# Macaron block: slot mixture-of-experts, causal rotary attention, the same mixture again

A Trainium2 kernel in Tile, and a series of changes to it. Each change is traced through the code, then its result is given.

The kernel calls `ffn(0, ...)`, then `attention`, then `ffn(1, True)` over sixteen batches whose tiles sit in sixteen `resident` slots that successive tensors of a batch reuse. Inside `ffn`, a dispatch loop gathers tokens into slots, `experts` streams three weight tiles per expert through eleven buffers, and `combine` spreads the slot outputs back over the tokens. TensorE instructions run in the order written, while VectorE and ScalarE evacuate PSUM and share the softmaxes and masks with GpSimd. Pools open and close as a stack, apart from `attw`, which stands on the right side, so the buffers of one phase take over the space of the phase before it. Dependencies between a tile's writers and readers, together with the slot counts of each tag, order the engines and the DMA loads.

## The inputs

The reference program's inputs, by name, type and shape:

~~~text
L0_attn_x: float32 [16, 512, 256]
L0_attn_Wq: float32 [256, 1024]
L0_attn_bq: float32 [1024]
L0_attn_Wkv: float32 [256, 2048]
L0_attn_bkv: float32 [2048]
L0_attn_Wo: float32 [1024, 256]
L0_attn_bo: float32 [256]
L0_ffn_slot_query: float32 [1, 16, 256]
L0_ffn_d_Wq: float32 [256, 256]
L0_ffn_d_Wk: float32 [256, 256]
L0_ffn_d_Wv: float32 [256, 256]
L0_ffn_d_Wo: float32 [256, 256]
L0_ffn_d_bq: float32 [256]
L0_ffn_d_bk: float32 [256]
L0_ffn_d_bv: float32 [256]
L0_ffn_d_bo: float32 [256]
L0_ffn_c_Wq: float32 [256, 256]
L0_ffn_c_Wk: float32 [256, 256]
L0_ffn_c_Wv: float32 [256, 256]
L0_ffn_c_Wo: float32 [256, 256]
L0_ffn_c_bq: float32 [256]
L0_ffn_c_bk: float32 [256]
L0_ffn_c_bv: float32 [256]
L0_ffn_c_bo: float32 [256]
L0_ffn_e_ln_g: float32 [16, 256]
L0_ffn_e_ln_b: float32 [16, 256]
L0_ffn_e_W1: float32 [16, 256, 1024]
L0_ffn_e_b1: float32 [16, 1024]
L0_ffn_e_Wg: float32 [16, 256, 1024]
L0_ffn_e_bg: float32 [16, 1024]
L0_ffn_e_W2: float32 [16, 1024, 256]
L0_ffn_e_b2: float32 [16, 256]
~~~

## The kernel

This version passes the check below.

~~~python
import math
from contextlib import ExitStack
import concourse.bass as bass
import concourse.tile as tile
from concourse import mybir
from concourse.masks import make_identity
from concourse._compat import with_exitstack
F32 = mybir.dt.float32
AF = mybir.ActivationFunctionType
ALU = mybir.AluOpType
AX = mybir.AxisListType
PSUM = bass.MemoryType.PSUM
P = 128
NB, S, D = 16, 512, 256
NT = S // P
NC = D // P
GB = 4
PB = 2
FH, DH = 16, 16
NS = 16
F = 1024
NF = F // P
NQ = 4
QW = F // NQ
NL = QW // P
R = P // NQ
EW = NC * F
EARLY, BUFS = 7, 11
AH, DQ = 16, 64
HG = 4
NHG = AH // HG
EPS = 1e-5
NEG = -1.0e30
BIG = 3.0e38
R_CBQ, R_CBK, R_CBV, R_B2, R_BQ, R_BK, R_BV, R_ALL = 0, 2, 4, 6, 38, 46, 54, 62
@with_exitstack
def macaron_kernel(ctx: ExitStack, tc: tile.TileContext, a: dict, out: bass.AP):
    nc = tc.nc
    ctx.enter_context(tc.manual_schedule(engines={mybir.EngineType.PE}))
    const = ctx.enter_context(tc.tile_pool(name="const", bufs=1))
    resident = ctx.enter_context(tc.tile_pool(name="resident", bufs=1))
    small = ctx.enter_context(tc.tile_pool(name="small", bufs=4))
    psum = ctx.enter_context(tc.tile_pool(name="psum", bufs=8, space=PSUM))
    def ps(name):
        return psum.tile([P, 512], F32, tag="b", name=name, bufs=8)
    def place(b, name):
        return resident.tile([P, NT * D], F32, tag=f"r{b}", name=f"{name}{b}")
    def by_token(t):
        return t.rearrange("p (t d) -> p t d", t=NT)
    def by_width(t):
        return t.rearrange("p (c s) -> p c s", c=NC)
    xin = a["attn_x"].rearrange("b (t p) d -> b p t d", p=P)
    xout = out.rearrange("b (t p) d -> b p t d", p=P)
    xs = [by_token(place(b, "x")) for b in range(NB)]
    def chunks(t, src, eng):
        eng.dma_start(t, src.rearrange("(c p) f -> p c f", p=P))
        return t
    ident = const.tile([P, P], F32, tag="ident", name="ident")
    make_identity(nc, ident)
    eps = const.tile([P, 1], F32, tag="eps", name="eps")
    nc.gpsimd.memset(eps, EPS)
    own = const.tile([P, P // DH], F32, tag="own", name="own")
    nc.gpsimd.memset(own, 1.0)
    nc.gpsimd.affine_select(out=own, in_=own, compare_op=ALU.is_ge, fill=0.0, base=0,
                            pattern=[[-DH, P // DH]], channel_multiplier=1)
    nc.gpsimd.affine_select(out=own, in_=own, compare_op=ALU.is_ge, fill=0.0, base=DH - 1,
                            pattern=[[DH, P // DH]], channel_multiplier=-1)
    own4 = const.tile([P, P // DH // 2], F32, tag="own4", name="own4")
    nc.vector.tensor_reduce(own4, own.rearrange("p (g h) -> p h g", g=2), AX.X, ALU.add)
    dcol = const.tile([P, 3 * NC], F32, tag="dcol", name="dcol")
    qk = const.tile([P, NC, FH * NS], F32, tag="qk", name="qk")
    sbias = const.tile([P, NC], F32, tag="sbias", name="sbias")
    bcol = const.tile([P, R_ALL], F32, tag="bcol", name="bcol")
    b1g = const.tile([P, 2, NS, NF], F32, tag="b1g", name="b1g")
    with tc.tile_pool(name="setup", bufs=1) as su:
        for t in range(NT):
            nc.sync.dma_start(xs[0][:, t, :], xin[0][:, t, :])
        sq = su.tile([NS, D], F32, tag="sq", name="sq")
        nc.scalar.dma_start(sq, a["slot_query"][0])
        d_wq = chunks(su.tile([P, NC, D], F32, tag="d_wq", name="d_wq"), a["d_Wq"], nc.sync)
        d_wk = chunks(su.tile([P, NC, D], F32, tag="d_wk", name="d_wk"), a["d_Wk"], nc.sync)
        drow = su.tile([3 * NC, P], F32, tag="drow", name="drow")
        for r, nm in enumerate(("d_bq", "d_bk", "d_bv")):
            nc.scalar.dma_start(drow[r * NC:(r + 1) * NC, :], a[nm].rearrange("(c p) -> c p", p=P))
        for b in range(1, NB):
            nc.sync.dma_start(xs[b], xin[b])
        pt = ps("p_sqT")
        for c in range(NC):
            nc.tensor.transpose(pt[:, c * NS:(c + 1) * NS], sq[:, c * P:(c + 1) * P], ident[:NS, :NS])
        nc.tensor.transpose(pt[:, 2 * NS:2 * NS + 3 * NC], drow, ident[:3 * NC, :3 * NC])
        sqT = su.tile([P, NC, NS], F32, tag="sqT", name="sqT")
        nc.vector.tensor_copy(sqT.rearrange("p c q -> p (c q)"), pt[:, :NC * NS])
        nc.vector.tensor_copy(dcol, pt[:, 2 * NS:2 * NS + 3 * NC])
        d_wkT = su.tile([P, NC, D], F32, tag="d_wkT", name="d_wkT")
        pw = ps("p_wkT")
        for c in range(NC):
            for k in range(NC):
                nc.tensor.transpose(pw[:, c * D + k * P:c * D + (k + 1) * P], d_wk[:, k, c * P:(c + 1) * P], ident)
        nc.scalar.copy(d_wkT.rearrange("p c d -> p (c d)"), pw)
        qT = su.tile([P, NC, NS], F32, tag="qT", name="qT")
        qbd = su.tile([P, NC, P], F32, tag="qbd", name="qbd")
        pq = ps("p_q")
        for c in range(NC):
            for k in range(NC):
                nc.tensor.matmul(pq[:, c * NS:(c + 1) * NS], d_wq[:, k, c * P:(c + 1) * P], sqT[:, k, :],
                                 start=(k == 0), stop=(k == NC - 1))
            nc.vector.tensor_scalar(qT[:, c, :], pq[:, c * NS:(c + 1) * NS], dcol[:, c:c + 1],
                                    1.0 / math.sqrt(DH), ALU.add, ALU.mult)
            nc.vector.tensor_tensor(
                qbd[:, c, :].rearrange("p (h q) -> p h q", q=NS),
                qT[:, c, :].unsqueeze(1).to_broadcast([P, P // DH, NS]),
                own.unsqueeze(2).to_broadcast([P, P // DH, NS]), ALU.mult)
        pk = ps("p_qk")
        for k in range(NC):
            for c in range(NC):
                nc.tensor.matmul(pk[:, k * FH * NS + c * P:k * FH * NS + (c + 1) * P],
                                 d_wkT[:, c, k * P:(k + 1) * P], qbd[:, c, :], start=True, stop=True)
        nc.vector.tensor_copy(qk.rearrange("p k q -> p (k q)"), pk)
        pb = ps("p_sb")
        for c in range(NC):
            nc.tensor.matmul(pb[:, c:c + 1], qbd[:, c, :], dcol[:, NC + c:NC + c + 1], start=True, stop=True)
        nc.vector.tensor_copy(sbias, pb[:, :NC])
    causal = const.tile([P, S], F32, tag="causal", name="causal")
    nc.gpsimd.memset(causal, 0.0)
    nc.gpsimd.affine_select(out=causal, in_=causal, compare_op=ALU.is_ge, fill=NEG, base=S - P,
                            pattern=[[-1, S]], channel_multiplier=1)
    def more_constants(su):
        brow = su.tile([R_ALL, P], F32, tag="brow", name="brow", bufs=1)
        for r, nm in ((R_CBQ, "c_bq"), (R_CBK, "c_bk"), (R_CBV, "c_bv")):
            nc.sync.dma_start(brow[r:r + NC, :], a[nm].rearrange("(c p) -> c p", p=P))
        nc.sync.dma_start(brow[R_B2:R_B2 + NS * NC, :], a["e_b2"].rearrange("e (c p) -> (e c) p", p=P))
        for r, src in ((R_BQ, a["attn_bq"]), (R_BK, a["attn_bkv"][0:AH * DQ])):
            for u in range(2):
                nc.sync.dma_start(
                    brow[r + u * NHG:r + (u + 1) * NHG, :].rearrange("g (j i) -> g j i", j=HG),
                    src.rearrange("(g j u i) -> g u j i", g=NHG, j=HG, u=2)[:, u])
        nc.sync.dma_start(brow[R_BV:R_ALL, :], a["attn_bkv"][AH * DQ:].rearrange("(c p) -> c p", p=P))
        brs = []
        for k, nm in enumerate(("e_b1", "e_bg")):
            br = su.tile([NS * NQ, QW], F32, tag=f"br{k}", name=f"br{k}", bufs=1)
            nc.sync.dma_start(br, a[nm].rearrange("e (q i) -> (e q) i", q=NQ))
            brs.append(br)
        def pieces():
            pt = ps("p_bcol")
            nc.tensor.transpose(pt[:, :R_ALL], brow, ident[:R_ALL, :R_ALL])
            nc.vector.tensor_copy(bcol, pt[:, :R_ALL])
            pt = ps("p_b1g")
            n = NS * NQ
            for k, br in enumerate(brs):
                for l in range(NL):
                    i = k * NL + l
                    nc.tensor.transpose(pt[:, i * n:(i + 1) * n], br.rearrange("r (p l) -> r l p", l=NL)[:, l],
                                        ident[:n, :n])
                    nc.vector.tensor_copy(b1g[:, k].rearrange("p e (l q) -> p l e q", l=NL)[:, l],
                                          pt[:, i * n:(i + 1) * n].rearrange("p (e q) -> p e q", q=NQ))
        return pieces
    mvs, rstds = {}, {}
    def token_stats(b, t):
        g = b // PB
        if b % PB == 0 and t == 0:
            mvs[g] = small.tile([P, PB * NT, 2], F32, tag=f"mv{g}", name=f"mv{g}", bufs=2)
        st = small.tile([P, 6], F32, tag="bnst", name=f"bnst{b}_{t}")
        nc.vector.bn_stats(st, xs[b][:, t, :])
        nc.vector.bn_aggr(mvs[g][:, (b % PB) * NT + t, :], st)
    def inverse_std(dst, var, n, name):
        std = small.tile([P, n], F32, tag=f"std{n}", name=f"std_{name}")
        nc.scalar.activation(std, var, AF.Sqrt, bias=eps)
        nc.vector.reciprocal(dst, std)
    def pair_stats(g):
        for b in range(g * PB, (g + 1) * PB):
            for t in range(NT):
                token_stats(b, t)
    def pair_rstd(g, parts=1):
        rstds[g] = small.tile([P, PB * NT], F32, tag=f"rstd{g}", name=f"rstd{g}", bufs=1)
        n = PB * NT // parts
        for i in range(parts):
            inverse_std(rstds[g][:, i * n:(i + 1) * n], mvs[g][:, i * n:(i + 1) * n, 1], n, f"g{g}_{i}")
    def normalized(pool, b, bufs):
        h = pool.tile([P, NT, D], F32, tag="h", name=f"h{b}", bufs=bufs)
        for t in range(NT):
            i = (b % PB) * NT + t
            nc.vector.tensor_scalar(h[:, t, :], xs[b][:, t, :], mvs[b // PB][:, i, 0:1],
                                    rstds[b // PB][:, i:i + 1], ALU.subtract, ALU.mult)
        return h
    def width_first(h, b, hT, c):
        pt = ps(f"p_hT{b}_{c}")
        for t in range(NT):
            nc.tensor.transpose(pt[:, t * P:(t + 1) * P], h[:, t, c * P:(c + 1) * P], ident)
        if c == 0:
            nc.scalar.copy(hT[:, c, :], pt)
        else:
            nc.vector.tensor_copy(hT[:, c, :], pt)
    def ffn(n, last, ahead=None, then=None):
        with ExitStack() as es:
            fs = es.enter_context(tc.tile_pool(name=f"ffn{n}", bufs=1))
            kT = fs.tile([P, NC, NB, NS], F32, tag="kT", name="kT")
            vT = fs.tile([P, NC, NB, NS], F32, tag="vT", name="vT")
            c_wo = fs.tile([P, NC, D], F32, tag="c_wo", name="c_wo")
            cbo = fs.tile([P, D], F32, tag="cbo", name="cbo")
            hTs = {}
            with tc.tile_pool(name=f"early{n}", bufs=1) as ew, tc.tile_pool(name=f"slots{n}", bufs=1) as ss:
                w = {nm: ss.tile([P, NC, D], F32, tag=nm, name=nm) for nm in ("c_Wk", "c_Wv", "c_Wq", "d_Wo")}
                d_wv = ss.tile([P, 2, D], F32, tag="o", name="d_wv")
                wvm = ss.tile([P, 2, NC, D], F32, tag="wvm", name="wvm")
                nc.scalar.dma_start(d_wv, a["d_Wv"].rearrange("(c p) f -> p c f", p=P))
                nc.gpsimd.memset(wvm, 0.0)
                for par in range(2):
                    for c in range(NC):
                        nc.gpsimd.tensor_copy(
                            wvm[:, par, c].rearrange("p (g two d) -> p g two d", two=2, d=DH)[:, :, par],
                            d_wv[:, c].rearrange("p (g two d) -> p g two d", two=2, d=DH)[:, :, par])
                rows = {}
                for nm, src in (("sqbo", a["slot_query"][0].unsqueeze(0).to_broadcast([P // NS, NS, D])),
                                ("dbo", a["d_bo"].partition_broadcast(P)),
                                ("ln_g", a["e_ln_g"].unsqueeze(0).to_broadcast([P // NS, NS, D])),
                                ("ln_b", a["e_ln_b"].unsqueeze(0).to_broadcast([P // NS, NS, D]))):
                    rows[nm] = ss.tile([P, D], F32, tag=nm, name=nm)
                    nc.sync.dma_start(rows[nm], src)
                for nm in w:
                    nc.sync.dma_start(w[nm], a[nm].rearrange("(c p) f -> p c f", p=P))
                nc.sync.dma_start(c_wo, a["c_Wo"].rearrange("(c p) f -> p c f", p=P))
                nc.sync.dma_start(cbo, a["c_bo"].partition_broadcast(P))
                nc.vector.tensor_scalar_mul(cbo, cbo, 0.5 / FH)
                nc.vector.tensor_tensor(rows["sqbo"], rows["sqbo"], rows["dbo"], ALU.add)
                load = Experts(ew)
                slots_and_experts(n, ss, load, w, wvm, rows, hTs, kT, vT)
            if ahead is not None:
                ahead()
            with tc.tile_pool(name=f"comb{n}", bufs=2) as cp:
                combine(n, cp, hTs, kT, vT, c_wo, cbo, last)
                if then is not None:
                    then()
    class Experts:
        def __init__(self, early):
            self.early, self.late, self.tiles, self.n = early, None, {}, 0
        def more(self, count=1):
            for _ in range(count):
                i, self.n = self.n, self.n + 1
                if i >= 3 * NS:
                    return
                e, k = divmod(i, 3)
                at = i if i < EARLY else i % BUFS
                pool = self.early if at < EARLY else self.late
                t = pool.tile([P, EW], F32, tag=f"w{at}", name=f"w{e}_{k}")
                src = a[("e_W1", "e_Wg", "e_W2")[k]][e]
                if k < 2:
                    nc.sync.dma_start(t, src.rearrange("(p c) f -> p (c f)", c=NC))
                    self.tiles[i] = t.rearrange("p (c f) -> p c f", c=NC)
                else:
                    nc.sync.dma_start(t.rearrange("p (q r) -> p q r", q=NQ),
                                      src.rearrange("(q p l) d -> p q (l d)", q=NQ, l=NL))
                    self.tiles[i] = t.rearrange("p (q l d) -> p q l d", q=NQ, l=NL)
        def of(self, e, k):
            while self.n <= 3 * e + k:
                self.more()
            return self.tiles[3 * e + k]
    def slots_and_experts(n, ss, load, w, wvm, rows, hTs, kT, vT):
        moT = ss.tile([P, NC, NB * NS], F32, tag="moT", name="moT")
        o = ss.tile([P, 2, D], F32, tag="o", name="o")
        oT = ss.tile([P, NC, NS, NB], F32, tag="oT", name="oT")
        hET = ss.tile([P, NC, NS + 1, NB], F32, tag="hET", name="hET")
        nc.gpsimd.memset(hET[:, :, NS, :], 0.0)
        def half_of_slots(m):
            po = ps(f"p_o{m}")
            for c in range(NC):
                nc.tensor.matmul(po[:, :D], moT[:, c, m * P:(m + 1) * P], w["d_Wo"][:, c, :],
                                 start=(c == 0), stop=(c == NC - 1))
            om = o[:, m, :]
            nc.vector.tensor_tensor(om, po[:, :D], rows["sqbo"], ALU.add)
            st = small.tile([P, 6], F32, tag="bnst", name=f"bnstE{m}")
            mv = small.tile([P, 2], F32, tag="mvE", name=f"mvE{m}")
            rs = small.tile([P, 1], F32, tag="rsE", name=f"rsE{m}")
            nc.vector.bn_stats(st, om)
            nc.vector.bn_aggr(mv, st)
            inverse_std(rs, mv[:, 1:2], 1, f"e{m}")
            hE = ss.tile([P, D], F32, tag="hE", name=f"hE{m}")
            nc.vector.tensor_scalar(hE, om, mv[:, 0:1], rs, ALU.subtract, ALU.mult)
            nc.vector.tensor_tensor(hE, hE, rows["ln_g"], ALU.mult)
            nc.vector.tensor_tensor(hE, hE, rows["ln_b"], ALU.add)
            def turned():
                pt = ps(f"p_oT{m}")
                for c in range(NC):
                    nc.tensor.transpose(pt[:, c * P:(c + 1) * P], om[:, c * P:(c + 1) * P], ident)
                for c in range(NC):
                    nc.tensor.transpose(pt[:, (NC + c) * P:(NC + c + 1) * P],
                                        hE.rearrange("p (i c) -> p c i", c=NC)[:, c], ident)
                nb = P // NS
                for c in range(NC):
                    nc.vector.tensor_copy(
                        hET[:, c, :NS, m * nb:(m + 1) * nb].rearrange("p e b -> p b e"),
                        pt[:, (NC + c) * P:(NC + c + 1) * P].rearrange("p (b e) -> p b e", e=NS))
                for c in range(NC):
                    b2 = bcol[:, R_B2:R_B2 + NS * NC].rearrange("p (e c) -> p c e", c=NC)[:, c]
                    nc.vector.tensor_tensor(
                        oT[:, c, :, m * nb:(m + 1) * nb].rearrange("p e b -> p b e"),
                        pt[:, c * P:(c + 1) * P].rearrange("p (b e) -> p b e", e=NS),
                        b2.unsqueeze(1).to_broadcast([P, nb, NS]), ALU.add)
            return turned
        def queries(b):
            pqs = []
            for c in range(NC):
                pq = ps(f"p_cq{b}_{c}")
                for k in range(NC):
                    nc.tensor.matmul(pq, w["c_Wq"][:, k, c * P:(c + 1) * P], hTs[b][:, k, :],
                                     start=(k == 0), stop=(k == NC - 1))
                pqs.append(pq)
            qT = by_width(place(b, f"cq{n}_"))
            for c in range(NC):
                bias = bcol[:, R_CBQ + c:R_CBQ + c + 1]
                if c == 0:
                    nc.scalar.activation(qT[:, c, :], pqs[c], AF.Identity, bias=bias)
                else:
                    nc.vector.tensor_scalar(qT[:, c, :], pqs[c], bias, 1.0, ALU.add, ALU.mult)
            hTs[b] = qT
        with tc.tile_pool(name=f"disp{n}", bufs=2) as dp:
            hs, ats, zT = {}, {}, None
            constants = more_constants(dp) if n == 0 else None
            tail = None
            load.more(EARLY)
            def norm(b):
                if b >= NB:
                    return
                if b % PB == 0:
                    pair_rstd(b // PB, PB if n == 0 and b == 0 else 1)
                hs[b] = normalized(dp, b, 4)
                if n == 0 and b % PB == 0 and b + PB < NB:
                    pair_stats(b // PB + 1)
            if n == 0:
                pair_stats(0)
            norm(0)
            norm(1)
            for i in range(NB + 2):
                if i < NB:
                    hTs[i] = by_width(place(i, f"hT{n}_"))
                    for c in range(NC):
                        width_first(hs[i], i, hTs[i], c)
                if i > 2:
                    atT = weights_transposed(dp, i - 2, ats.pop(i - 2))
                if 0 <= i - 1 < NB:
                    ats[i - 1] = slot_weights(dp, i - 1, hTs[i - 1])
                if i == 2:
                    atT = weights_transposed(dp, 0, ats.pop(0))
                if i == 5 and n == 0:
                    constants()
                if i > 0:
                    norm(i + 1)
                if i >= 2:
                    b = i - 2
                    if b % GB == 0:
                        if b > 0:
                            gathered(b // GB - 1, zT, moT, wvm)
                        zT = dp.tile([P, NC, FH, GB, NS], F32, tag="zT", name=f"zT{b}", bufs=1)
                    slot_sums(b, zT, hs.pop(b), atT)
                    if b == NB // 2:
                        tail = half_of_slots(0)
                    if b == NB // 2 + 1:
                        tail()
            queries(0)
            gathered(NB // GB - 1, zT, moT, wvm)
            queries(1)
            tail = half_of_slots(1)
        with tc.tile_pool(name=f"late{n}", bufs=1) as lw, tc.tile_pool(name=f"exp{n}", bufs=2) as ep:
            load.late = lw
            load.more(BUFS - EARLY)
            queries(2)
            queries(3)
            tail()
            experts(ep, load, w, hET, oT, kT, vT, [lambda b=b: queries(b) for b in range(4, NB)])
    def slot_weights(dp, b, hT):
        at = dp.tile([P, NC, S], F32, tag="at", name=f"at{b}")
        rsum = small.tile([P, NC], F32, tag="rsum", name=f"rsum{b}")
        mx = small.tile([P, NC], F32, tag="nmx", name=f"nmx{b}")
        for c in range(NC):
            psc = ps(f"p_ds{b}_{c}")
            for k in range(NC):
                nc.tensor.matmul(psc, qk[:, k, c * P:(c + 1) * P], hT[:, k, :], start=(k == 0), stop=(k == NC - 1))
            nc.vector.tensor_reduce(mx[:, c:c + 1], psc, AX.X, ALU.max)
            nc.gpsimd.tensor_tensor(mx[:, c:c + 1], mx[:, c:c + 1], sbias[:, c:c + 1], ALU.add)
            nc.gpsimd.tensor_tensor(mx[:, c:c + 1], sbias[:, c:c + 1], mx[:, c:c + 1], ALU.subtract)
            nc.scalar.activation(at[:, c, :], psc, AF.Exp, bias=mx[:, c:c + 1], accum_out=rsum[:, c:c + 1])
        rinv = small.tile([P, NC], F32, tag="rinv", name=f"rinv{b}")
        nc.vector.reciprocal(rinv, rsum)
        for c in range(NC):
            nc.gpsimd.tensor_scalar(at[:, c, :], at[:, c, :], rinv[:, c:c + 1], 1.0, ALU.mult, ALU.mult)
        return at
    def weights_transposed(dp, b, at):
        atT = dp.tile([P, NT, FH * NS], F32, tag="atT", name=f"atT{b}", bufs=1)
        for t0 in range(0, NT, 2):
            pt = ps(f"p_atT{b}_{t0}")
            for t in range(2):
                for c in range(NC):
                    nc.tensor.transpose(pt[:, t * 256 + c * P:t * 256 + (c + 1) * P],
                                        at[:, c, (t0 + t) * P:(t0 + t + 1) * P], ident)
            dst = atT[:, t0:t0 + 2, :].rearrange("p t q -> p (t q)")
            if t0 == 0:
                nc.scalar.copy(dst, pt)
            else:
                nc.vector.tensor_copy(dst, pt)
        return atT
    def slot_sums(b, zT, h, atT):
        pz = ps(f"p_z{b}")
        for c in range(NC):
            for t in range(NT):
                nc.tensor.matmul(pz[:, c * 256:(c + 1) * 256], h[:, t, c * P:(c + 1) * P], atT[:, t, :],
                                 start=(t == 0), stop=(t == NT - 1))
        nc.vector.tensor_copy(zT[:, :, :, b % GB, :], pz.rearrange("p (c h q) -> p c h q", c=NC, h=FH))
    def gathered(g, zT, moT, wvm):
        w = GB * NS
        pm = ps(f"p_mo{g}")
        for m in range(NC):
            for par in range(2):
                for c in range(NC):
                    for q in range(NQ):
                        h = m * (FH // 2) + q * 2 + par
                        nc.tensor.matmul(pm[q * R:(q + 1) * R, m * w:(m + 1) * w],
                                         wvm[:, par, c, m * P + q * R:m * P + (q + 1) * R],
                                         zT[:, c, h].rearrange("p b q -> p (b q)"),
                                         start=(par == 0 and c == 0), stop=(par == 1 and c == NC - 1))
        for m in range(NC):
            nc.vector.tensor_scalar(moT[:, m, g * w:(g + 1) * w], pm[:, m * w:(m + 1) * w],
                                    dcol[:, 2 * NC + m:2 * NC + m + 1], 1.0, ALU.add, ALU.mult)
    def experts(ep, load, w, hET, oT, kT, vT, fillers):
        o2T = ep.tile([P, NC, NS, NB], F32, tag="o2T", name="o2T", bufs=1)
        ugs = []
        for i in range(2):
            ug = ep.tile([P, NL, NQ, R], F32, tag=f"ug{i}", name=f"ug{i}", bufs=1)
            nc.gpsimd.memset(ug, 0.0)
            ugs.append(ug)
        pus, raws, ys = {}, {}, {}
        def hidden(e, k):
            if k == 0:
                pus[e] = ps(f"p_u{e}")
            wk = load.of(e, k)
            for c in range(NC):
                for q in range(NQ):
                    nc.tensor.matmul(pus[e][q * R:(q + 1) * R, k * QW:(k + 1) * QW],
                                     hET[:, c, e:e + 2, :].rearrange("p e b -> p (e b)"),
                                     wk[:, c, q * QW:(q + 1) * QW], start=(c == 0), stop=(c == NC - 1))
            if k == 1:
                raws[e] = ep.tile([P, 2, P, NL], F32, tag="raw", name=f"raw{e}")
                nc.scalar.copy(raws[e].rearrange("p k i l -> p (k i l)"), pus.pop(e))
        def gate(e):
            raw = raws.pop(e)
            pt = ps(f"p_raw{e}")
            for k in range(2):
                for l in range(NL):
                    i = k * NL + l
                    nc.tensor.transpose(pt[:, i * P:(i + 1) * P], raw[:, k, :, l], ident)
            u = ep.tile([P, 2, NF, NB], F32, tag="u", name=f"u{e}")
            nc.vector.tensor_tensor(u, pt.rearrange("p (k f r) -> p k f r", k=2, f=NF)[:, :, :, :NB],
                                    b1g[:, :, e, :].unsqueeze(3).to_broadcast([P, 2, NF, NB]), ALU.add)
            nc.scalar.activation(u, u, AF.Silu)
            nc.vector.tensor_tensor(ugs[e % 2].rearrange("p l q r -> p (l q) r")[:, :, :NB], u[:, 0], u[:, 1],
                                    ALU.mult)
        def back(e):
            w2 = load.of(e, 2)
            py = ps(f"p_y{e}")
            for l in range(NL):
                for q in range(NQ):
                    nc.tensor.matmul(py[q * R:(q + 1) * R, :D], ugs[e % 2][:, l, q, :], w2[:, q, l, :],
                                     start=(l == 0), stop=(l == NL - 1))
            ys[e] = ep.tile([P, D], F32, tag="y", name=f"y{e}")
            nc.scalar.copy(ys[e], py[:, :D])
        def onto_slots(e):
            y = ys.pop(e)
            pf = ps(f"p_f{e}")
            for c in range(NC):
                nc.tensor.transpose(pf[:, c * P:(c + 1) * P], y[:, c * P:(c + 1) * P], ident)
            to = o2T[:, :, e, :]
            nc.vector.tensor_reduce(to, pf[:, :NC * P].rearrange("p (c q r) -> p c r q", c=NC, q=NQ)[:, :, :NB, :],
                                    AX.X, ALU.add)
            nc.vector.tensor_tensor(to, to, oT[:, :, e, :], ALU.add)
        def keys_values(e0, ne):
            for dst, wm, r, s in ((kT, w["c_Wk"], R_CBK, 1.0 / math.sqrt(DH)), (vT, w["c_Wv"], R_CBV, 1.0)):
                pk = ps(f"p_kv{r}_{e0}")
                for c in range(NC):
                    at = pk[:, c * ne * NB:(c + 1) * ne * NB]
                    for k in range(NC):
                        nc.tensor.matmul(at, wm[:, k, c * P:(c + 1) * P],
                                         o2T[:, k, e0:e0 + ne].rearrange("p e b -> p (e b)"),
                                         start=(k == 0), stop=(k == NC - 1))
                    nc.vector.tensor_scalar(dst[:, c, :, e0:e0 + ne].rearrange("p b e -> p e b"),
                                            at.rearrange("p (e b) -> p e b", b=NB),
                                            bcol[:, r + c:r + c + 1], s, ALU.add, ALU.mult)
        for e in range(NS + 3):
            if e < NS:
                hidden(e, 0)
                hidden(e, 1)
            if 0 <= e - 2 < NS:
                back(e - 2)
            if 0 <= e - 1 < NS:
                gate(e - 1)
            if 0 <= e - 3 < NS:
                onto_slots(e - 3)
            if (2 <= e < 11 or e >= NS) and fillers:
                fillers.pop(0)()
            if 0 <= e - 3 < NS and (e - 3) % 4 == 3:
                keys_values(e - 6, 4)
            load.more(3)
        for one in fillers:
            one()
    def combine(n, cp, qTs, kT, vT, c_wo, cbo, last):
        xl, vws, ats, atTs, src = {}, {}, {}, {}, xout if n else xin
        def of_slots(b):
            bds = []
            for nm, t, mask in (("kbd", kT, own4), ("vbd", vT, own)):
                n = mask.shape[1]
                bd = cp.tile([P, NC, n * NS], F32, tag=nm, name=f"{nm}{b}")
                nc.gpsimd.tensor_tensor(
                    bd.rearrange("p c (h e) -> p c h e", e=NS),
                    t[:, :, b, :].unsqueeze(2).to_broadcast([P, NC, n, NS]),
                    mask.unsqueeze(1).unsqueeze(3).to_broadcast([P, NC, n, NS]), ALU.mult)
                bds.append(bd)
            return bds
        def values(b, vbd):
            vws[b] = cp.tile([P, NC, D], F32, tag="vw", name=f"vw{b}", bufs=4)
            pc = ps(f"p_vw{b}")
            for c in range(NC):
                nc.tensor.matmul(pc[:, c * D:(c + 1) * D], vbd[:, c, :], c_wo[:, c, :], start=True, stop=True)
            nc.vector.scalar_tensor_tensor(vws[b], pc.rearrange("p (c d) -> p c d", c=NC), 0.5,
                                           cbo.unsqueeze(1).to_broadcast([P, NC, D]), ALU.mult, ALU.add)
        def weigh(b, kbd):
            H4 = P // DH // 2
            pss = [ps(f"p_cs{b}_{g}") for g in range(2)]
            for t in range(NT):
                for c in range(NC):
                    for g in range(2):
                        rows = slice(g * P // 2, (g + 1) * P // 2)
                        at = (t * NC + c) * H4 * NS
                        nc.tensor.matmul(pss[g][:, at:at + H4 * NS], qTs[b][rows, c, t * P:(t + 1) * P],
                                         kbd[rows, c, :], start=True, stop=True)
            ng = NT * NC * H4
            at = cp.tile([P, NT * NC, 2, H4, NS], F32, tag="cat", name=f"cat{b}", bufs=4)
            for g in range(2):
                sc = pss[g].rearrange("p (g e) -> p g e", e=NS)
                mx = small.tile([P, ng], F32, tag="mx", name=f"mx{b}_{g}")
                nc.vector.tensor_reduce(mx, sc, AX.X, ALU.max)
                nc.vector.tensor_tensor(
                    at[:, :, g], pss[g].rearrange("p (x h e) -> p x h e", h=H4, e=NS),
                    mx.rearrange("p (x h) -> p x h", h=H4).unsqueeze(3).to_broadcast([P, NT * NC, H4, NS]),
                    ALU.subtract)
            flat = at.rearrange("p x g h e -> p (x g h e)")
            grouped = at.rearrange("p x g h e -> p (x g h) e")
            nc.scalar.activation(flat, flat, AF.Exp)
            sm = small.tile([P, 2 * ng], F32, tag="sm", name=f"sm{b}")
            nc.vector.tensor_reduce(sm, grouped, AX.X, ALU.add)
            nc.vector.reciprocal(sm, sm)
            for i in range(2):
                part = slice(i * ng, (i + 1) * ng)
                nc.gpsimd.tensor_tensor(grouped[:, part], grouped[:, part],
                                        sm[:, part].unsqueeze(2).to_broadcast([P, ng, NS]), ALU.mult)
            ats[b] = flat
        def turned(j):
            b, t0 = divmod(j, NT // 2)
            at = ats[b][:, t0 * 512:(t0 + 1) * 512]
            atTs[j] = cp.tile([P, NC, 2 * P], F32, tag="catT", name=f"catT{j}")
            pt = ps(f"p_catT{j}")
            for c in range(NC):
                for t in range(2):
                    nc.tensor.transpose(pt[:, c * 256 + t * P:c * 256 + (t + 1) * P],
                                        at[:, t * 256 + c * P:t * 256 + (c + 1) * P], ident)
            nc.scalar.copy(atTs[j].rearrange("p c q -> p (c q)"), pt)
        def onto_tokens(j):
            b, t0 = divmod(j, NT // 2)
            atT = atTs.pop(j)
            py = ps(f"p_cy{j}")
            for t in range(2):
                for c in range(NC):
                    nc.tensor.matmul(py[:, t * D:(t + 1) * D], atT[:, c, t * P:(t + 1) * P], vws[b][:, c, :],
                                     start=(c == 0), stop=(c == NC - 1))
            if t0 == 0:
                xs[b] = by_token(place(b, f"x{n + 1}_"))
            xt = xs[b][:, 2 * t0:2 * t0 + 2, :]
            nc.vector.tensor_tensor(xt, py.rearrange("p (t d) -> p t d", t=2), xl[b][:, 2 * t0:2 * t0 + 2, :],
                                    ALU.add)
            if last:
                nc.sync.dma_start(xout[b][:, 2 * t0:2 * t0 + 2, :], xt)
        def fetch(b):
            if b < NB:
                xl[b] = cp.tile([P, NT, D], F32, tag="xl", name=f"xl{n}_{b}", bufs=4)
                nc.sync.dma_start(xl[b], src[b])
        kbd, vbd = of_slots(0)
        for b in range(3):
            fetch(b)
        for b in range(NB + 2):
            if b < NB:
                weigh(b, kbd)
            if b >= 2:
                turned(2 * b - 4)
            if b < NB:
                values(b, vbd)
                if b + 1 < NB:
                    kbd, vbd = of_slots(b + 1)
                fetch(b + 3)
            if b >= 2:
                turned(2 * b - 3)
                onto_tokens(2 * b - 4)
                onto_tokens(2 * b - 3)
    def attention_weights(aw):
        wq = aw.tile([P, NC, AH * DQ], F32, tag="wq", name="wq")
        wk = aw.tile([P, NC, AH * DQ], F32, tag="wk", name="wk")
        wv = aw.tile([P, NC, AH * DQ], F32, tag="wv", name="wv")
        wo = aw.tile([P, AH * DQ // P, D], F32, tag="wo", name="wo")
        cos = aw.tile([P, S], F32, tag="cos", name="cos")
        sin = aw.tile([P, S], F32, tag="sin", name="sin")
        for t, src in ((wq, a["attn_Wq"]), (wk, a["attn_Wkv"][:, 0:AH * DQ])):
            cols = src.rearrange("(c p) (g j u i) -> c g u p j i", p=P, g=NHG, j=HG, u=2)
            for hg in range(NHG):
                for c in range(NC):
                    for u in range(2):
                        at = (hg * 2 + u) * P
                        nc.sync.dma_start(t[:, c, at:at + P].rearrange("p (j i) -> p j i", j=HG),
                                          cols[c, hg, u])
        nc.sync.dma_start(wv, a["attn_Wkv"][:, AH * DQ:].rearrange("(c p) f -> p c f", p=P))
        nc.sync.dma_start(cos, a["cos"])
        nc.sync.dma_start(sin, a["sin"])
        nc.sync.dma_start(wo, a["attn_Wo"].rearrange("(c p) d -> p c d", p=P))
        row = aw.tile([P, D], F32, tag="row", name="row")
        nc.sync.dma_start(row, a["attn_bo"].partition_broadcast(P))
        return wq, wk, wv, wo, cos, sin, row
    def attention(wq, wk, wv, wo, cos, sin, row):
        with tc.tile_pool(name="att", bufs=2) as ap:
            hTs, hs = {}, {}
            def enter(b):
                if b % PB == 0 and b > 0:
                    pair_rstd(b // PB)
                if b % PB == PB - 1 and b + 1 < NB:
                    pair_stats((b + 1) // PB)
                hs[b] = normalized(ap, b, 1)
                for t in range(NT):
                    nc.gpsimd.tensor_tensor(xs[b][:, t, :], xs[b][:, t, :], row, ALU.add)
            def width(b):
                if b >= NB:
                    return []
                enter(b)
                hTs[b] = ap.tile([P, NC, S], F32, tag="hT", name=f"ahT{b}")
                return [lambda c=c: width_first(hs[b], b, hTs[b], c) for c in range(NC)]
            def rotated(b, hg, nm, w, r):
                prods = {}
                def half(u):
                    pq = ps(f"p_{nm}{b}_{hg}_{u}")
                    for k in range(NC):
                        nc.tensor.matmul(pq, w[:, k, (hg * 2 + u) * P:(hg * 2 + u + 1) * P], hTs[b][:, k, :],
                                         start=(k == 0), stop=(k == NC - 1))
                    bias = bcol[:, r + u * NHG + hg:r + u * NHG + hg + 1]
                    for i, tab in ((0, cos), (1, sin)) if u == 0 else ((2, sin), (3, cos)):
                        m = ap.tile([P, S], F32, tag=f"rope{i}", name=f"rope{nm}{b}_{hg}_{i}", bufs=2 - i // 2)
                        nc.vector.scalar_tensor_tensor(m, pq, bias, tab, ALU.add, ALU.mult)
                        prods[i] = m
                dst = ap.tile([P, HG // 2, S], F32, tag=f"{nm}T", name=f"{nm}T{b}_{hg}")
                def second():
                    half(1)
                    nc.gpsimd.tensor_tensor(prods[0], prods[0], prods[2], ALU.subtract)
                    nc.gpsimd.tensor_tensor(prods[1], prods[1], prods[3], ALU.add)
                    for j in range(HG):
                        for u in range(2):
                            p0 = (j % 2) * DQ + u * (DQ // 2)
                            nc.sync.dma_start(dst[p0:p0 + DQ // 2, j // 2, :],
                                              prods[u][j * 32:(j + 1) * 32, :])
                return dst, [lambda: half(0), second]
            def values(b, hg):
                v = ap.tile([P, NT, HG * DQ], F32, tag="v", name=f"v{b}_{hg}")
                def two(t0):
                    pv = ps(f"p_v{b}_{hg}_{t0}")
                    for t in range(2):
                        for k in range(NC):
                            nc.tensor.matmul(pv[:, t * 256:(t + 1) * 256],
                                             hTs[b][:, k, (t0 + t) * P:(t0 + t + 1) * P],
                                             wv[:, k, hg * HG * DQ:(hg + 1) * HG * DQ],
                                             start=(k == 0), stop=(k == NC - 1))
                    nc.scalar.copy(v[:, t0:t0 + 2, :].rearrange("p t d -> p (t d)"), pv)
                return v, [lambda: two(0), lambda: two(2)]
            qoff = [P * i * (i + 1) // 2 for i in range(NT + 1)]
            koff = [0]
            for i in range(NT):
                koff.append(koff[-1] + S - i * P)
            def weigh(b, hg, pair, qT, kT):
                nm = f"{b}_{hg}_{pair}"
                pr = [ap.tile([P, qoff[NT]], F32, tag="pr", name=f"pr{nm}_{j}", bufs=3) for j in range(2)]
                mn = small.tile([P, NT, 2], F32, tag="amn", name=f"amn{nm}")
                rs = small.tile([P, NT, 2], F32, tag="ars", name=f"ars{nm}")
                place, banks = {}, {}
                for i in reversed(range(NT)):
                    w = (i + 1) * P
                    for j in range(2):
                        if i > 0:
                            banks[i, j] = ps(f"p_as{nm}_{i}_{j}")
                        psc = banks[max(i, 1), j]
                        at = psc[:, 2 * P:3 * P] if i == 0 else psc[:, :w]
                        pp = slice(j * DQ, (j + 1) * DQ)
                        nc.tensor.matmul(at, qT[pp, pair, i * P:(i + 1) * P], kT[pp, pair, :w],
                                         start=True, stop=True)
                        place[i, j] = at
                for i in reversed(range(NT)):
                    w = (i + 1) * P
                    for j in range(2):
                        blk = pr[j][:, qoff[i]:qoff[i + 1]]
                        nc.vector.tensor_tensor_reduce(
                            out=blk, in0=place[i, j], in1=causal[:, S - w:], scale=-1.0 / math.sqrt(DQ),
                            scalar=BIG, op0=ALU.add, op1=ALU.min, accum_out=mn[:, i, j:j + 1])
                        nc.scalar.activation(blk, blk, AF.Exp, bias=mn[:, i, j:j + 1], scale=-1.0,
                                             accum_out=rs[:, i, j:j + 1])
                for i in reversed(range(NT)):
                    nc.vector.reciprocal(rs[:, i, :], rs[:, i, :])
                    for j in range(2):
                        blk = pr[j][:, qoff[i]:qoff[i + 1]]
                        nc.gpsimd.tensor_scalar(blk, blk, rs[:, i, j:j + 1], 1.0, ALU.mult, ALU.mult)
                return pr
            def turned(nm, pr):
                prT = [ap.tile([P, koff[NT]], F32, tag="prT", name=f"prT{nm}_{j}") for j in range(2)]
                def columns(j, ts):
                    pt = ps(f"p_prT{nm}_{j}_{ts[0]}")
                    at = 0
                    for t in ts:
                        for i in range(t, NT):
                            nc.tensor.transpose(pt[:, at:at + P], pr[j][:, qoff[i] + t * P:qoff[i] + (t + 1) * P],
                                                ident)
                            at += P
                    nc.scalar.copy(prT[j][:, koff[ts[0]]:koff[ts[0]] + at], pt[:, :at])
                return prT, [lambda j=j, ts=ts: columns(j, ts)
                             for ts in ((2, 3), (1,), (0,)) for j in range(2)]
            def sum_values(nm, hg, pair, prT, v, oT):
                po = ps(f"p_av{nm}")
                for t in range(NT):
                    for j in range(2):
                        hd = (pair * 2 + j) * DQ
                        nc.tensor.matmul(po[j * DQ:(j + 1) * DQ, t * P:], v[:, t, hd:hd + DQ],
                                         prT[j][:, koff[t]:koff[t + 1]], start=(t == 0), stop=(t == NT - 1))
                bias = bcol[:, R_BV + hg * (HG // 2) + pair:R_BV + hg * (HG // 2) + pair + 1]
                nc.vector.tensor_scalar(oT[:, pair, :], po, bias, 1.0, ALU.add, ALU.mult)
            def leave(b, hg, oT):
                def two(t0):
                    py = ps(f"p_ay{b}_{hg}_{t0}")
                    for t in range(2):
                        for pair in range(HG // 2):
                            nc.tensor.matmul(py[:, t * D:(t + 1) * D],
                                             oT[:, pair, (t0 + t) * P:(t0 + t + 1) * P],
                                             wo[:, hg * (HG // 2) + pair, :],
                                             start=(pair == 0), stop=(pair == HG // 2 - 1))
                    xt = xs[b][:, t0:t0 + 2, :]
                    nc.vector.tensor_tensor(xt, py.rearrange("p (t d) -> p t d", t=2), xt, ALU.add)
                    if hg == NHG - 1:
                        for t in range(2):
                            token_stats(b, t0 + t)
                        nc.sync.dma_start(xout[b][:, t0:t0 + 2, :], xt)
                return [lambda: two(0), lambda: two(2)]
            units = [(b, hg) for b in range(NB) for hg in range(NHG)]
            q, k, v, oT, prT, pr = {}, {}, {}, {}, {}, {}
            def pair_name(p):
                return "_".join(map(str, (*units[p // 2], p % 2)))
            def queries_keys(u):
                if u >= len(units):
                    return []
                b, hg = units[u]
                q[u], one = rotated(b, hg, "q", wq, R_BQ)
                k[u], two = rotated(b, hg, "k", wk, R_BK)
                return one + two
            def some_values(u):
                if u >= len(units):
                    return []
                v[u], pieces = values(*units[u])
                return pieces
            def scores(p):
                if p // 2 < len(units):
                    pr[p] = weigh(*units[p // 2], p % 2, q[p // 2], k[p // 2])
            def turn(p, work):
                pieces = []
                if p // 2 < len(units):
                    prT[p], pieces = turned(pair_name(p), pr.pop(p))
                order = work[:3] + pieces[:3] + work[3:4] + pieces[3:] + work[4:]
                for one in order:
                    one()
            for one in width(0) + queries_keys(0) + some_values(0) + queries_keys(1):
                one()
            scores(0)
            turn(0, [])
            for p in range(2 * len(units)):
                u, pair = divmod(p, 2)
                scores(p + 1)
                if pair == 0:
                    oT[u] = ap.tile([P, HG // 2, S], F32, tag="oT", name=f"aoT{u}")
                sum_values(pair_name(p), units[u][1], pair, prT.pop(p), v[u], oT[u])
                if pair == 0:
                    out_of = leave(*units[u - 1], oT.pop(u - 1)) if u else []
                    late = width(units[u + 2][0]) if u + 2 < len(units) and units[u + 2][1] == 0 else []
                    turn(p + 1, out_of + some_values(u + 1) + late)
                else:
                    turn(p + 1, queries_keys(u + 2))
            for one in leave(*units[-1], oT.pop(len(units) - 1)):
                one()
    with ExitStack() as es:
        held = []
        def ahead():
            held.extend(attention_weights(es.enter_context(tc.tile_pool(name="attw", bufs=1, side="right"))))
        def first_stats():
            pair_stats(0)
            pair_rstd(0)
        ffn(0, False, ahead, first_stats)
        attention(*held)
    ffn(1, True)
_INS = [
    "L0_attn_x", "L0_attn_Wq", "L0_attn_bq", "L0_attn_Wkv", "L0_attn_bkv", "L0_attn_Wo", "L0_attn_bo",
    "L0_ffn_slot_query", "L0_ffn_d_Wq", "L0_ffn_d_Wk", "L0_ffn_d_Wv", "L0_ffn_d_Wo", "L0_ffn_d_bq",
    "L0_ffn_d_bk", "L0_ffn_d_bv", "L0_ffn_d_bo", "L0_ffn_c_Wq", "L0_ffn_c_Wk", "L0_ffn_c_Wv", "L0_ffn_c_Wo",
    "L0_ffn_c_bq", "L0_ffn_c_bk", "L0_ffn_c_bv", "L0_ffn_c_bo", "L0_ffn_e_ln_g", "L0_ffn_e_ln_b",
    "L0_ffn_e_W1", "L0_ffn_e_b1", "L0_ffn_e_Wg", "L0_ffn_e_bg", "L0_ffn_e_W2", "L0_ffn_e_b2",
]
def _rotary_tables():
    import numpy as np
    inv = np.float32(1.0) / np.power(np.float32(10000.0), np.arange(0, DQ, 2, dtype=np.float32) / np.float32(DQ))
    ang = inv.astype(np.float32)[:, None] * np.arange(S, dtype=np.float32)[None, :]
    return {"cos": np.tile(np.cos(ang), (HG, 1)), "sin": np.tile(np.sin(ang), (HG, 1))}
def kernel(**inputs):
    import numpy as _np
    import concourse.bacc as _bacc
    import concourse.tile as _tile
    from concourse import mybir as _mybir
    from concourse.bass_utils import run_bass_kernel_spmd as _run
    nc = _bacc.Bacc("TRN2", target_bir_lowering=False, num_devices=1)
    arrays, args = {}, {}
    given = {n.removeprefix("L0_").removeprefix("ffn_"): inputs[n] for n in _INS} | _rotary_tables()
    for name, v in given.items():
        v = _np.ascontiguousarray(v)
        arrays[f"in_{name}_dram"] = v
        args[name] = nc.dram_tensor(f"in_{name}_dram", v.shape, _mybir.dt.from_np(v.dtype), kind="ExternalInput").ap()
    out = nc.dram_tensor("out_0_dram", (NB, S, D), F32, kind="ExternalOutput").ap()
    with _tile.TileContext(nc) as tc:
        macaron_kernel(tc, args, out)
    r = _run(nc, [arrays], core_ids=[0])
    return r.results[0]["out_0_dram"]
~~~

## The check

Each version is built for the chip and then run in the instruction-level simulator with its race detector on. The run must end, and the outputs must be finite and agree with the reference within bounds. A version can fail by a data race (a PSUM bank conflict among them), a semaphore race, a deadlock, NaN or inf, wrong values, a read of memory that it has not written, or a refusal by the build. The simulator fills memory that was never written with NaN and refuses most reads of bytes that still belong to an earlier tile. Tile gives a tile its slot at its first write; tiles of one tag take their slots in the order in which the code first writes them, while other ready work may be reordered; a deadlock over slots is found when the kernel is built.

## Change 1, to the kernel above

This one passes the check and is taken as given; a later change starts from it.

~~~diff
--- before.py
+++ after.py
@@ -579,6 +579,7 @@
             if b < NB:
                 xl[b] = cp.tile([P, NT, D], F32, tag="xl", name=f"xl{n}_{b}", bufs=4)
                 nc.sync.dma_start(xl[b], src[b])
+        nj = NB * NT // 2
         kbd, vbd = of_slots(0)
         for b in range(3):
             fetch(b)
~~~

## Change 2, on top of change 1

~~~diff
--- before.py
+++ after.py
@@ -65,8 +65,6 @@
                             pattern=[[-DH, P // DH]], channel_multiplier=1)
     nc.gpsimd.affine_select(out=own, in_=own, compare_op=ALU.is_ge, fill=0.0, base=DH - 1,
                             pattern=[[DH, P // DH]], channel_multiplier=-1)
-    own4 = const.tile([P, P // DH // 2], F32, tag="own4", name="own4")
-    nc.vector.tensor_reduce(own4, own.rearrange("p (g h) -> p h g", g=2), AX.X, ALU.add)
     dcol = const.tile([P, 3 * NC], F32, tag="dcol", name="dcol")
     qk = const.tile([P, NC, FH * NS], F32, tag="qk", name="qk")
     sbias = const.tile([P, NC], F32, tag="sbias", name="sbias")
@@ -503,13 +501,12 @@
         xl, vws, ats, atTs, src = {}, {}, {}, {}, xout if n else xin
         def of_slots(b):
             bds = []
-            for nm, t, mask in (("kbd", kT, own4), ("vbd", vT, own)):
-                n = mask.shape[1]
-                bd = cp.tile([P, NC, n * NS], F32, tag=nm, name=f"{nm}{b}")
+            for nm, t in (("kbd", kT), ("vbd", vT)):
+                bd = cp.tile([P, NC, P], F32, tag=nm, name=f"{nm}{b}")
                 nc.gpsimd.tensor_tensor(
                     bd.rearrange("p c (h e) -> p c h e", e=NS),
-                    t[:, :, b, :].unsqueeze(2).to_broadcast([P, NC, n, NS]),
-                    mask.unsqueeze(1).unsqueeze(3).to_broadcast([P, NC, n, NS]), ALU.mult)
+                    t[:, :, b, :].unsqueeze(2).to_broadcast([P, NC, P // DH, NS]),
+                    own.unsqueeze(1).unsqueeze(3).to_broadcast([P, NC, P // DH, NS]), ALU.mult)
                 bds.append(bd)
             return bds
         def values(b, vbd):
@@ -519,40 +516,28 @@
                 nc.tensor.matmul(pc[:, c * D:(c + 1) * D], vbd[:, c, :], c_wo[:, c, :], start=True, stop=True)
             nc.vector.scalar_tensor_tensor(vws[b], pc.rearrange("p (c d) -> p c d", c=NC), 0.5,
                                            cbo.unsqueeze(1).to_broadcast([P, NC, D]), ALU.mult, ALU.add)
-        def weigh(b, kbd):
-            H4 = P // DH // 2
-            pss = [ps(f"p_cs{b}_{g}") for g in range(2)]
-            for t in range(NT):
-                for c in range(NC):
-                    for g in range(2):
-                        rows = slice(g * P // 2, (g + 1) * P // 2)
-                        at = (t * NC + c) * H4 * NS
-                        nc.tensor.matmul(pss[g][:, at:at + H4 * NS], qTs[b][rows, c, t * P:(t + 1) * P],
-                                         kbd[rows, c, :], start=True, stop=True)
-            ng = NT * NC * H4
-            at = cp.tile([P, NT * NC, 2, H4, NS], F32, tag="cat", name=f"cat{b}", bufs=4)
-            for g in range(2):
-                sc = pss[g].rearrange("p (g e) -> p g e", e=NS)
-                mx = small.tile([P, ng], F32, tag="mx", name=f"mx{b}_{g}")
-                nc.vector.tensor_reduce(mx, sc, AX.X, ALU.max)
-                nc.vector.tensor_tensor(
-                    at[:, :, g], pss[g].rearrange("p (x h e) -> p x h e", h=H4, e=NS),
-                    mx.rearrange("p (x h) -> p x h", h=H4).unsqueeze(3).to_broadcast([P, NT * NC, H4, NS]),
-                    ALU.subtract)
-            flat = at.rearrange("p x g h e -> p (x g h e)")
-            grouped = at.rearrange("p x g h e -> p (x g h) e")
-            nc.scalar.activation(flat, flat, AF.Exp)
-            sm = small.tile([P, 2 * ng], F32, tag="sm", name=f"sm{b}")
-            nc.vector.tensor_reduce(sm, grouped, AX.X, ALU.add)
+        def weigh(j, kbd):
+            b, t0 = divmod(j, NT // 2)
+            psc = ps(f"p_cs{j}")
+            for t in range(2):
+                tok = slice((2 * t0 + t) * P, (2 * t0 + t + 1) * P)
+                for c in range(NC):
+                    nc.tensor.matmul(psc[:, t * 256 + c * P:t * 256 + (c + 1) * P], qTs[b][:, c, tok], kbd[:, c, :],
+                                     start=True, stop=True)
+            sc = psc.rearrange("p (g e) -> p g e", e=NS)
+            ng = 2 * FH
+            mx = small.tile([P, ng], F32, tag="mx", name=f"mx{j}")
+            nc.vector.tensor_reduce(mx, sc, AX.X, ALU.max)
+            at = cp.tile([P, ng, NS], F32, tag="cat", name=f"cat{j}", bufs=5)
+            nc.vector.tensor_tensor(at, sc, mx.unsqueeze(2).to_broadcast([P, ng, NS]), ALU.subtract)
+            nc.scalar.activation(at, at, AF.Exp)
+            sm = small.tile([P, ng], F32, tag="sm", name=f"sm{j}")
+            nc.vector.tensor_reduce(sm, at, AX.X, ALU.add)
             nc.vector.reciprocal(sm, sm)
-            for i in range(2):
-                part = slice(i * ng, (i + 1) * ng)
-                nc.gpsimd.tensor_tensor(grouped[:, part], grouped[:, part],
-                                        sm[:, part].unsqueeze(2).to_broadcast([P, ng, NS]), ALU.mult)
-            ats[b] = flat
+            nc.gpsimd.tensor_tensor(at, at, sm.unsqueeze(2).to_broadcast([P, ng, NS]), ALU.mult)
+            ats[j] = at.rearrange("p g e -> p (g e)")
         def turned(j):
-            b, t0 = divmod(j, NT // 2)
-            at = ats[b][:, t0 * 512:(t0 + 1) * 512]
+            at = ats.pop(j)
             atTs[j] = cp.tile([P, NC, 2 * P], F32, tag="catT", name=f"catT{j}")
             pt = ps(f"p_catT{j}")
             for c in range(NC):
@@ -583,20 +568,21 @@
         kbd, vbd = of_slots(0)
         for b in range(3):
             fetch(b)
-        for b in range(NB + 2):
-            if b < NB:
-                weigh(b, kbd)
-            if b >= 2:
-                turned(2 * b - 4)
-            if b < NB:
-                values(b, vbd)
-                if b + 1 < NB:
-                    kbd, vbd = of_slots(b + 1)
-                fetch(b + 3)
-            if b >= 2:
-                turned(2 * b - 3)
-                onto_tokens(2 * b - 4)
-                onto_tokens(2 * b - 3)
+        for j in range(nj + 4):
+            b = j // 2
+            if j < nj:
+                weigh(j, kbd)
+                if j % 2 == 0:
+                    values(b, vbd)
+                    if b + 1 < NB:
+                        nxt = of_slots(b + 1)
+                    fetch(b + 3)
+                else:
+                    kbd, vbd = nxt
+            if 0 <= j - 3 < nj:
+                turned(j - 3)
+            if j >= 4:
+                onto_tokens(j - 4)
     def attention_weights(aw):
         wq = aw.tile([P, NC, AH * DQ], F32, tag="wq", name="wq")
         wk = aw.tile([P, NC, AH * DQ], F32, tag="wk", name="wk")
~~~

The change makes `weigh` handle half a batch per call against a full-width `kbd` masked by `own`, drops `own4`, and restaggers the loop of `combine`. Two things are to be checked: whether five `cat` slots cover every tile written by `weigh` before `turned` has read it, and whether each `weigh` and `values` call receives the `kbd` and `vbd` of its own batch.

`weigh(j, kbd)` fills tile `cat{j}`, and trip j afterwards calls `turned(j - 3)`, which transposes `cat{j-3}`. When `weigh(j, kbd)` writes, tiles j-3 to j are in use: four, against `bufs=5`. Tile j takes the slot of tile j-5, whose transposes were issued in trip j-2 and need nothing from tile j. The 36 trips of `range(nj + 4)` give `turned` the indices 0 to 31, and `onto_tokens(j - 4)` finds an `atTs` entry made one trip earlier. The five slots cover every tile.

Trip 2b calls `weigh` and `values(b, vbd)` and only then binds `of_slots(b + 1)` to `nxt`. Trip 2b+1 calls `weigh` before `kbd, vbd = nxt`. Both halves of batch b therefore use `kbd{b}`, and the rebinding in trip 31 has no later reader. `kbd{b+1}` reuses the slot of `kbd{b-1}`, last read in trip 2b-1.

`own` keeps rows 16h to 16h+15 for head h, so each 16 columns of a 128-row product hold one head's scores. No remaining line reads `own4`.

Verdict: it passes the check.

Result: the version passed the check.

## Change 3, on top of change 2

~~~diff
--- before.py
+++ after.py
@@ -198,7 +198,7 @@
             hTs = {}
             with tc.tile_pool(name=f"early{n}", bufs=1) as ew, tc.tile_pool(name=f"slots{n}", bufs=1) as ss:
                 w = {nm: ss.tile([P, NC, D], F32, tag=nm, name=nm) for nm in ("c_Wk", "c_Wv", "c_Wq", "d_Wo")}
-                d_wv = ss.tile([P, 2, D], F32, tag="o", name="d_wv")
+                d_wv = ss.tile([P, NC, D], F32, tag="d_wv", name="d_wv")
                 wvm = ss.tile([P, 2, NC, D], F32, tag="wvm", name="wvm")
                 nc.scalar.dma_start(d_wv, a["d_Wv"].rearrange("(c p) f -> p c f", p=P))
                 nc.gpsimd.memset(wvm, 0.0)
~~~

The change gives `d_wv` a tag of its own in the `slots` pool, where it had shared tag `o` with the slot outputs. Two things are to be checked: whether the pools open together with `slots` still fit in SBUF with one more buffer, and whether the copies into `wvm` read `d_wv` only after its load has landed.

SBUF is fullest when `exp` opens above `late`, with `disp` already closed. In bytes per partition, small tiles padded to 32, the open pools hold: `const` 6,016, `resident` 16 × 4,096 = 65,536, `small` 3,712, `ffn` 7,168, `early` 7 × 8,192 = 57,344, `late` 4 × 8,192 = 32,768, `exp` 12,288. `slots` held 25,728, and a separate `[P, NC, D]` buffer makes it 27,776. The sum is 212,608. The page "SBUF — State Buffer" of the Trainium skill gives 224 KiB less 16 KiB of descriptor scratch, which is about 212,800, so about 200 bytes remain. `disp` needs 39,424 where `late` and `exp` need 45,056, so the dispatch phase fits too.

`nc.scalar.dma_start(d_wv, ...)` is the only writer of `d_wv`, and four `nc.gpsimd.tensor_copy` calls read it. Both name the same tile, so a read-after-write dependency makes the copies wait for the load's completion. `NC` is 2, so the shape is unchanged. `o` now holds its slot alone and is first written in `half_of_slots(0)`.

Verdict: it passes the check.

Result: the version passed the check.

## Change 4, on top of change 2

~~~diff
--- before.py
+++ after.py
@@ -198,7 +198,7 @@
             hTs = {}
             with tc.tile_pool(name=f"early{n}", bufs=1) as ew, tc.tile_pool(name=f"slots{n}", bufs=1) as ss:
                 w = {nm: ss.tile([P, NC, D], F32, tag=nm, name=nm) for nm in ("c_Wk", "c_Wv", "c_Wq", "d_Wo")}
-                d_wv = ss.tile([P, 2, D], F32, tag="o", name="d_wv")
+                d_wv = ss.tile([P, NC, D], F32, tag="d_wv", name="d_wv")
                 wvm = ss.tile([P, 2, NC, D], F32, tag="wvm", name="wvm")
                 nc.scalar.dma_start(d_wv, a["d_Wv"].rearrange("(c p) f -> p c f", p=P))
                 nc.gpsimd.memset(wvm, 0.0)
@@ -528,7 +528,7 @@
             ng = 2 * FH
             mx = small.tile([P, ng], F32, tag="mx", name=f"mx{j}")
             nc.vector.tensor_reduce(mx, sc, AX.X, ALU.max)
-            at = cp.tile([P, ng, NS], F32, tag="cat", name=f"cat{j}", bufs=5)
+            at = cp.tile([P, ng, NS], F32, tag="cat", name=f"cat{j}", bufs=7)
             nc.vector.tensor_tensor(at, sc, mx.unsqueeze(2).to_broadcast([P, ng, NS]), ALU.subtract)
             nc.scalar.activation(at, at, AF.Exp)
             sm = small.tile([P, ng], F32, tag="sm", name=f"sm{j}")
~~~

The change gives `d_wv` its own tag in the `slots` pool and raises the `cat` buffers in `combine` from five to seven. Two things are to be checked: whether `comb` with seven `cat` slots fits in SBUF beside the pools open with it, `attw` included, and whether `slots` with a separate `d_wv` fits beside `early`, `disp`, `late` and `exp`.

`comb` opens after `early` and `slots` have closed. Its tags take, in bytes per partition: `kbd` and `vbd` 2 × 1,024 each, `vw` 4 × 2,048, `catT` 2 × 2,048, `xl` 4 × 4,096, and `cat` 7 × 2,048 = 14,336, together 47,104. In the first `ffn`, `attw` stands beside it with four 8,192-byte weights, `cos`, `sin` and `row`: 37,888. With `const` 6,016, `resident` 65,536, `small` 3,712 and `ffn` 7,168 the sum is 167,424. The limit, 224 KiB less 16 KiB of scratch, is about 212,800, so `comb` fits with room to spare.

`slots` grows from 25,728 to 27,776 with the separate `d_wv`. During dispatch, `disp` adds 39,424 to `early`'s 57,344 and the four pools named above. It closes before `late` (32,768) and `exp` (12,288) open, and these two together are larger. That fullest moment sums to 212,608, which leaves about 200 bytes.

With seven slots, tile j of `cat` replaces tile j-7, which `turned` read in trip j-4, so the write order stays safe.

Verdict: it passes the check.

Result: the version passed the check.
